# Hand-off of the third normalized activation between the vector, tensor and scalar engines in the batch-pipelined combine phase

A Trainium2 kernel in raw Bass, reviewed for correctness before it was run.

## The reference

~~~python
import numpy as np
import jax
import jax.numpy as jnp
def _softmax(x, axis=-1):
    return jax.nn.softmax(x, axis=axis)
def _gelu(x):
    return jax.nn.gelu(x, approximate=True)
def _silu(x):
    return jax.nn.silu(x)
def _sigmoid(x):
    return jax.nn.sigmoid(x)
def _layernorm(x, axis=-1, eps=1e-05):
    m = jnp.mean(x, axis=axis, keepdims=True)
    v = jnp.var(x, axis=axis, keepdims=True)
    return (x - m) / jnp.sqrt(v + eps)
def _scatter_add(tgt, idx, src, axis=0):
    return tgt.at[idx].add(src)
def _segment_sum(src, seg, n):
    return jax.ops.segment_sum(src, seg, n)
kernel_name = 'mk_xattn_ffn_d2_seqx_r4_0dec0f'
def setup_inputs(seed: int=0):
    np.random.seed(seed)
    _w = jnp.asarray
    def _rec_inputs():
        import jax
        import jax.numpy as jnp
        _rk = jax.random.key(seed)
        x = 7.22e-05 + 1 * jax.random.normal(jax.random.fold_in(_rk, 1), (4, 512, 512), jnp.float32)
        _lenS = 512 - jax.random.randint(jax.random.fold_in(_rk, 7), (4,), 0, max(1, 512 // 4) + 1, jnp.int32)
        _lenS2 = 512 - jax.random.randint(jax.random.fold_in(_rk, 8), (4,), 0, max(1, 512 // 4) + 1, jnp.int32)
        _ctx_1024P = jax.random.normal(jax.random.fold_in(_rk, 11), (4, 16, 256), jnp.float32)
        _ctx_1024c = jax.random.dirichlet(jax.random.fold_in(_rk, 511), 0.3 * jnp.ones((16,), jnp.float32), (4, 512))
        _ctx_1024t = jnp.einsum('bsk,bkd->bsd', _ctx_1024c, _ctx_1024P)
        _ctx_1024t = _ctx_1024t * jax.lax.rsqrt(jnp.mean(jnp.square(_ctx_1024t)) + 1e-12) * 0.953939
        ctx_1024 = 2.81802e-05 + 1.00001 * (_ctx_1024t + 0.3 * jax.random.normal(jax.random.fold_in(_rk, 611), (4, 512, 256), jnp.float32))
        return (x, ctx_1024)
    x, ctx_1024 = _rec_inputs()
    def _L0_xattn_setup():
        import jax, jax.numpy as jnp
        import numpy as np
        key = jax.random.key(seed)
        ks = jax.random.split(key, 6)
        B, L, N, C, D = (8, 128, 512, 256, 128)
        return {'teacher_logits': jax.random.normal(ks[0], (B, L, N), dtype=jnp.float32), 'teacher_features': jax.random.normal(ks[1], (B, N, C), dtype=jnp.float32), 'Wq': jax.random.normal(ks[2], (D, C), dtype=jnp.float32) * (1.0 / np.sqrt(C)), 'bq': jnp.zeros((D,), dtype=jnp.float32), 'Wk': jax.random.normal(ks[3], (D, C), dtype=jnp.float32) * (1.0 / np.sqrt(C)), 'bk': jnp.zeros((D,), dtype=jnp.float32)}
    _L0_xattn_all = _L0_xattn_setup()
    _L0_xattn_in = {k: v for k, v in _L0_xattn_all.items() if k in ('Wq', 'bq', 'Wk', 'bk')}
    del _L0_xattn_all
    def _L0_ffn_setup():
        import jax, jax.numpy as jnp
        import numpy as np
        B, T, D, F, E, K = (2, 256, 512, 192, 16, 2)
        key = jax.random.key(seed)
        k0, k1, k2, k3, k4 = jax.random.split(key, 5)
        scale = 0.02
        return {'x': jax.random.normal(k0, (B, T, D), dtype=jnp.float32), 'router_w': jax.random.normal(k1, (D, E), dtype=jnp.float32) * scale, 'gate_w': jax.random.normal(k2, (E, D, F), dtype=jnp.float32) * scale, 'up_w': jax.random.normal(k3, (E, D, F), dtype=jnp.float32) * scale, 'down_w': jax.random.normal(k4, (E, F, D), dtype=jnp.float32) * scale}
    _L0_ffn_all = _L0_ffn_setup()
    _L0_ffn_in = {k: v for k, v in _L0_ffn_all.items() if k in ('router_w', 'gate_w', 'up_w', 'down_w')}
    del _L0_ffn_all
    def _L1_xattn_setup():
        import jax, jax.numpy as jnp
        import numpy as np
        B_, L_, D_MODEL = (4, 512, 256)
        D_STATE, D_CONV, EXPAND = (16, 4, 2)
        D_INNER = EXPAND * D_MODEL
        DT_RANK = (D_MODEL + 15) // 16
        def silu(x):
            return x * jax.nn.sigmoid(x)
        key = jax.random.key(seed)
        ks = jax.random.split(key, 10)
        f32 = jnp.float32
        hidden_states = jax.random.normal(ks[0], (B_, L_, D_MODEL), dtype=f32)
        z = jax.random.normal(ks[1], (B_, D_INNER, L_), dtype=f32)
        in_proj_w = jax.random.normal(ks[2], (D_INNER, D_MODEL), dtype=f32) * 0.02
        conv_w = jax.random.normal(ks[3], (D_INNER, 1, D_CONV), dtype=f32) * 0.1
        conv_b = jax.random.normal(ks[4], (D_INNER,), dtype=f32) * 0.02
        x_proj_w = jax.random.normal(ks[5], (DT_RANK + 2 * D_STATE, D_INNER), dtype=f32) * 0.02
        dt_proj_w = jax.random.uniform(ks[6], (D_INNER, DT_RANK), dtype=f32, minval=-DT_RANK ** (-0.5), maxval=DT_RANK ** (-0.5))
        dt = jnp.exp(jax.random.uniform(ks[7], (D_INNER,), dtype=f32, minval=np.log(0.001), maxval=np.log(0.1)))
        dt_proj_b = jnp.log(jnp.expm1(dt))
        A_log = jnp.log(jnp.broadcast_to(jnp.arange(1, D_STATE + 1, dtype=f32), (D_INNER, D_STATE)))
        D = jnp.ones((D_INNER,), f32)
        return {'hidden_states': hidden_states, 'z': z, 'in_proj_w': in_proj_w, 'conv_w': conv_w, 'conv_b': conv_b, 'x_proj_w': x_proj_w, 'dt_proj_w': dt_proj_w, 'dt_proj_b': dt_proj_b, 'A_log': A_log, 'D': D}
    _L1_xattn_all = _L1_xattn_setup()
    _L1_xattn_in = {k: v for k, v in _L1_xattn_all.items() if k in ('in_proj_w', 'conv_w', 'conv_b', 'x_proj_w', 'dt_proj_w', 'dt_proj_b', 'A_log', 'D')}
    del _L1_xattn_all
    def _L1_ffn_setup():
        import jax, jax.numpy as jnp
        import numpy as np
        B, S, D = (2, 1024, 512)
        E, DFF = (8, 2048)
        TOP_K = 2
        key = jax.random.key(seed)
        ks = jax.random.split(key, 4)
        scale_in = 1.0 / np.sqrt(D)
        scale_ff = 1.0 / np.sqrt(DFF)
        return {'hidden_states': jax.random.normal(ks[0], (B, S, D), dtype=jnp.float32), 'gate_w': jax.random.normal(ks[1], (E, D), dtype=jnp.float32) * scale_in, 'w1': jax.random.normal(ks[2], (E, D, DFF), dtype=jnp.float32) * scale_in, 'b1': jnp.zeros((E, DFF), dtype=jnp.float32), 'w2': jax.random.normal(ks[3], (E, DFF, D), dtype=jnp.float32) * scale_ff, 'b2': jnp.zeros((E, D), dtype=jnp.float32)}
    _L1_ffn_all = _L1_ffn_setup()
    _L1_ffn_in = {k: v for k, v in _L1_ffn_all.items() if k in ('gate_w', 'w1', 'b1', 'w2', 'b2')}
    del _L1_ffn_all
    return {'x': x, 'ctx_1024': ctx_1024, 'L0_xattn_Wq': _L0_xattn_in['Wq'], 'L0_xattn_bq': _L0_xattn_in['bq'], 'L0_xattn_Wk': _L0_xattn_in['Wk'], 'L0_xattn_bk': _L0_xattn_in['bk'], 'L0_ffn_router_w': _L0_ffn_in['router_w'], 'L0_ffn_gate_w': _L0_ffn_in['gate_w'], 'L0_ffn_up_w': _L0_ffn_in['up_w'], 'L0_ffn_down_w': _L0_ffn_in['down_w'], 'L1_xattn_in_proj_w': _L1_xattn_in['in_proj_w'], 'L1_xattn_conv_w': _L1_xattn_in['conv_w'], 'L1_xattn_conv_b': _L1_xattn_in['conv_b'], 'L1_xattn_x_proj_w': _L1_xattn_in['x_proj_w'], 'L1_xattn_dt_proj_w': _L1_xattn_in['dt_proj_w'], 'L1_xattn_dt_proj_b': _L1_xattn_in['dt_proj_b'], 'L1_xattn_A_log': _L1_xattn_in['A_log'], 'L1_xattn_D': _L1_xattn_in['D'], 'L1_ffn_gate_w': _L1_ffn_in['gate_w'], 'L1_ffn_w1': _L1_ffn_in['w1'], 'L1_ffn_b1': _L1_ffn_in['b1'], 'L1_ffn_w2': _L1_ffn_in['w2'], 'L1_ffn_b2': _L1_ffn_in['b2']}
def reference(x, ctx_1024, L0_xattn_Wq, L0_xattn_bq, L0_xattn_Wk, L0_xattn_bk, L0_ffn_router_w, L0_ffn_gate_w, L0_ffn_up_w, L0_ffn_down_w, L1_xattn_in_proj_w, L1_xattn_conv_w, L1_xattn_conv_b, L1_xattn_x_proj_w, L1_xattn_dt_proj_w, L1_xattn_dt_proj_b, L1_xattn_A_log, L1_xattn_D, L1_ffn_gate_w, L1_ffn_w1, L1_ffn_b1, L1_ffn_w2, L1_ffn_b2):
    import jax
    import jax.numpy as jnp
    def _L0_xattn_ref(teacher_logits, teacher_features, Wq, bq, Wk, bk):
        import jax, jax.numpy as jnp
        import numpy as np
        query = jnp.einsum('bnc,dc->bnd', teacher_features, Wq) + bq
        key = jnp.einsum('bnc,dc->bnd', teacher_features, Wk) + bk
        energy = jnp.einsum('bnd,bmd->bnm', query, key)
        attention = jax.nn.softmax(energy, axis=-1)
        x_m = jnp.einsum('bln,bmn->blm', teacher_logits, attention)
        return x_m
    def _L0_ffn_ref(x, router_w, gate_w, up_w, down_w):
        import jax, jax.numpy as jnp
        import numpy as np
        B, T, D, F, E, K = (2, 256, 512, 192, 16, 2)
        scores = jnp.einsum('btd,de->bte', x, router_w).astype(jnp.float32)
        probs = jax.nn.softmax(scores, axis=-1)
        routing_weights, routing_idx = jax.lax.top_k(probs, K)
        routing_weights = routing_weights / jnp.sum(routing_weights, axis=-1, keepdims=True)
        routing_weights = routing_weights.astype(x.dtype)
        one_hot = jax.nn.one_hot(routing_idx, E, dtype=x.dtype)
        combine = jnp.einsum('btk,btke->bte', routing_weights, one_hot)
        g = jnp.einsum('btd,edf->ebtf', x, gate_w)
        u = jnp.einsum('btd,edf->ebtf', x, up_w)
        h = jax.nn.silu(g) * u
        expert_out = jnp.einsum('ebtf,efd->ebtd', h, down_w)
        out = jnp.einsum('ebtd,bte->btd', expert_out, combine)
        return out
    def _L1_xattn_ref(hidden_states, z, in_proj_w, conv_w, conv_b, x_proj_w, dt_proj_w, dt_proj_b, A_log, D):
        import jax, jax.numpy as jnp
        import numpy as np
        B_, L_, D_MODEL = (4, 512, 256)
        D_STATE, D_CONV, EXPAND = (16, 4, 2)
        D_INNER = EXPAND * D_MODEL
        DT_RANK = (D_MODEL + 15) // 16
        def silu(x):
            return x * jax.nn.sigmoid(x)
        Bsz, L, _ = hidden_states.shape
        d_inner, _, d_conv = conv_w.shape
        dt_rank = dt_proj_w.shape[1]
        d_state = A_log.shape[1]
        x = jnp.einsum('bld,ed->bel', hidden_states, in_proj_w)
        xc = jax.lax.conv_general_dilated(x, conv_w, window_strides=(1,), padding=[(d_conv - 1, 0)], feature_group_count=d_inner, dimension_numbers=('NCH', 'OIH', 'NCH'))
        x = silu(xc + conv_b[None, :, None])
        x_dbl = jnp.einsum('bdl,ed->bel', x, x_proj_w)
        dt_low, Bm, Cm = jnp.split(x_dbl, [dt_rank, dt_rank + d_state], axis=1)
        dt = jnp.einsum('brl,dr->bdl', dt_low, dt_proj_w)
        dt = jax.nn.softplus(dt + dt_proj_b[None, :, None])
        A = -jnp.exp(A_log)
        dt_t = jnp.moveaxis(dt, -1, 0)
        B_t = jnp.moveaxis(Bm, -1, 0)
        C_t = jnp.moveaxis(Cm, -1, 0)
        u_t = jnp.moveaxis(x, -1, 0)
        def step(state, inp):
            d, b, c, u = inp
            dA = jnp.exp(d[..., None] * A)
            state = state * dA + (d * u)[..., None] * b[:, None, :]
            y = jnp.einsum('bdn,bn->bd', state, c)
            return (state, y)
        state0 = jnp.zeros((Bsz, d_inner, d_state), x.dtype)
        _, ys = jax.lax.scan(step, state0, (dt_t, B_t, C_t, u_t))
        y = jnp.moveaxis(ys, 0, 2)
        y = y + D[None, :, None] * x
        y = y * silu(z)
        return jnp.swapaxes(y, 1, 2)
    def _L1_ffn_ref(hidden_states, gate_w, w1, b1, w2, b2):
        import jax, jax.numpy as jnp
        import numpy as np
        B, S, D = (2, 1024, 512)
        E, DFF = (8, 2048)
        TOP_K = 2
        b, s, d = hidden_states.shape
        x = hidden_states.reshape(-1, d)
        router_logits = x @ gate_w.T
        _, sel = jax.lax.top_k(router_logits.sum(axis=0), TOP_K)
        rw = jax.nn.softmax(router_logits[:, sel].astype(jnp.float32), axis=1)
        rw = rw.astype(x.dtype)
        w1s, b1s = (w1[sel], b1[sel])
        w2s, b2s = (w2[sel], b2[sel])
        h = jax.nn.gelu(jnp.einsum('nd,kdf->knf', x, w1s) + b1s[:, None, :])
        y = jnp.einsum('knf,kfd->knd', h, w2s) + b2s[:, None, :]
        out = jnp.einsum('nk,knd->nd', rw, y)
        return out.reshape(b, s, -1)
    x = x + _L0_xattn_ref(_layernorm(x, axis=-1), ctx_1024, L0_xattn_Wq, L0_xattn_bq, L0_xattn_Wk, L0_xattn_bk)
    x = x + _L0_ffn_ref(_layernorm(x, axis=-1), L0_ffn_router_w, L0_ffn_gate_w, L0_ffn_up_w, L0_ffn_down_w)
    x = x + _L1_xattn_ref(ctx_1024, _layernorm(x, axis=-1), L1_xattn_in_proj_w, L1_xattn_conv_w, L1_xattn_conv_b, L1_xattn_x_proj_w, L1_xattn_dt_proj_w, L1_xattn_dt_proj_b, L1_xattn_A_log, L1_xattn_D)
    x = x + _L1_ffn_ref(_layernorm(x, axis=-1), L1_ffn_gate_w, L1_ffn_w1, L1_ffn_b1, L1_ffn_w2, L1_ffn_b2)
    return x
_drawn_inputs = setup_inputs
def setup_inputs(seed=0):
    import zlib
    import numpy as np
    out = dict(_drawn_inputs(seed))
    spreads = {'L0_xattn_bq': (0.0, 0.1),
     'L0_xattn_bk': (0.0, 2.0),
     'L1_xattn_D': (1.0, 0.6),
     'L1_ffn_b1': (0.0, 0.408),
     'L1_ffn_b2': (0.0, 0.279)}
    factors = {'L0_ffn_router_w': 3.497,
     'L0_ffn_gate_w': 3.325,
     'L0_ffn_up_w': 3.277,
     'L0_ffn_down_w': 3.269,
     'L1_xattn_in_proj_w': 3.667,
     'L1_xattn_conv_w': 3.742,
     'L1_xattn_conv_b': 8.0,
     'L1_xattn_x_proj_w': 8.0,
     'L1_xattn_dt_proj_w': 8.0,
     'L1_xattn_dt_proj_b': 8.0,
     'L1_xattn_A_log': 8.0}
    for name, (base, spread) in spreads.items():
        noise = np.random.default_rng([zlib.crc32(name.encode()), seed]).standard_normal(out[name].shape)
        drawn = base * np.exp(spread * noise) if base else spread * noise
        out[name] = jnp.asarray(drawn.astype(out[name].dtype))
    for name, factor in factors.items():
        out[name] = (out[name] * factor).astype(out[name].dtype)
    return out
~~~

## The kernel before

This version failed with a data race:

~~~text
RaceCondition: Single-core race (core 0)
WRITE(ZN3) without proper synchronization with prior op READ(ZN3) which is PE instruction #1148, but this WRITE is only synchronized with PE instructions through #1147.
Prior Instruction I-6601 :  PE Matmult wait:S[xn3_ready]>=R[PE_tmp_6598] out=[dt.float32@bank4_set:[[512, 128], [1, 128]]] in=[dt.float32@ident_set:[[128, 128], [1, 128]], dt.float32@ZN3_set:[[2048, 128], [1, 128]]] start_tensor_calc=True stop_tensor_calc=True is_transpose=True tile_size=(128, 128) tile_position=(0, 0) 
Current Instruction I-5064 : DVE TensorScalarPtr wait:S[rstd3_ready]>=R[DVE_tmp_4989] out=[dt.float32@ZN3_set:[[2048, 128], [1, 512]]] in=[dt.float32@X3_set:[[2048, 128], [1, 512]], dt.float32@mv3_set:[[8, 128], [1, 1]], dt.float32@rstd3_set:[[4, 128], [1, 1]]] op0=AluOpType.subtract reverse0=False op1=AluOpType.mult reverse1=False apply_transpose=False is_tensor_scalar_addr=False is_scalar_tensor_tensor=False is_tensor_tensor_scan=False negate_second_output=False  update:S[xn3_ready]++1
~~~

Parts that the change does not touch are left out, as marked.

~~~python
from contextlib import ExitStack, contextmanager
import concourse.bass as bass
from concourse import mybir
ALU = mybir.AluOpType
ACT = mybir.ActivationFunctionType
AX = mybir.AxisListType.X
F32 = mybir.dt.float32
F32R = mybir.dt.float32r
I32 = mybir.dt.int32
U32 = mybir.dt.uint32
ds = bass.ds
P = 128
EPS = 1e-5
TOP = 2
DMA = 16
A_RING = 2
S_RING = 4
BC_RING = 4
GROUP = 4
AHEAD = 2
WQ = 4
class Steps:
# ... lines 23 to 40 left out
def build_program(nc, x, ctx, Wq, bq, Wk, bk, router_w, gate_w, up_w, down_w, in_w, conv_w, conv_b,
                  xp_w, dtp_w, dtp_b, A_log, D_skip, gate2_w, w1, b1, w2, b2, out):
    B, L, DM = x.shape
    C = ctx.shape[2]
    CK = C // P
    T = L // P
    NT = B * T
    K = DM // P
    E, _, F = gate_w.shape
    FH = F // 2
    NS = A_log.shape[1]
    DI = in_w.shape[0]
    DC = DI // P
    R = dtp_w.shape[1]
    TAPS = conv_w.shape[2]
    XD = R + 2 * NS
    E2, _, FF = w1.shape
    FT = FF // P
    SLOT_TILES = B * L * TOP // P + E
    SLOTS = SLOT_TILES * P
    assert DI == DM == L and SLOT_TILES == (B - 1) * NS and F == 2 * FH and TAPS == 4 and E == NS
    def dram(name, shape):
        return nc.dram_tensor(name, shape, F32, kind="Internal").ap()
# ... lines 64 to 72 left out
    with top:
        def sem(name):
            return top.enter_context(nc.semaphore(name))
        def sb(stack, name, shape, dt=F32):
            return stack.enter_context(nc.sbuf_tensor(name, shape, dt))
        PS = [top.enter_context(nc.psum_tensor(f"bank{i}", [P, 512], F32)) for i in range(8)]
# ... lines 79 to 92 left out
        DT = sb(a, "DT", [P, B, DC, L])
        DTU = sb(a, "DTU", [P, B, DC, L])
        ctxT = sb(a, "ctxT", [P, CK, B * L])
        U = sb(a, "U", [P, DC, L])
# ... lines 97 to 106 left out
        SC = sb(a, "SC", [P, NT, E])
# ... lines 108 to 121 left out
        XP = sb(s, "XP", [P, DC, L + TAPS - 1])
        XH = sb(s, "XH", [P, DC, L])
        TH = sb(s, "TH", [P, DC, L])
        ZZ = sb(s, "ZZ", [P, DC, L])
        WW = sb(s, "WW", [P, DC, L])
        ND = sb(s, "ND", [P, DC, L])
        RL = sb(s, "RL", [P, DC, L])
# ... lines 129 to 135 left out
        S = [sb(m, f"S{i}", [P, DC, L]) for i in range(S_RING)]
# ... lines 137 to 139 left out
        XB = sb(q, "XB", [P, T, DM])
        XN = sb(q, "XN", [P, T, DM])
        XNT = sb(q, "XNT", [P, K, L])
        ATT = sb(q, "ATT", [P, K, L])
        PR = sb(q, "PR", [P, T, L])
        QKT = sb(q, "QKT", [P, 2, L])
# ... lines 146 to 154 left out
        IF = sb(r, "IF", [P, TOP, NT])
        OH = sb(r, "OH", [P, TOP, NT, E])
        MM = sb(r, "MM", [P, NT, E])
        PX = sb(r, "PX", [P, NT + 1, E])
        PO = sb(r, "PO", [P, NT, E])
        PSEL = sb(r, "PSEL", [P, TOP, NT, E])
# ... lines 161 to 176 left out
        WGU = [sb(f, f"WGU{i}", [P, K, 2, F]) for i in range(2)]
        WD = [sb(f, f"WD{i}", [FH, 2, DM]) for i in range(2)]
        XG = [sb(f, f"XG{i}", [P, DM]) for i in range(2)]
        XGT = [sb(f, f"XGT{i}", [P, K, P]) for i in range(2)]
        gcol = [sb(f, f"gcol{i}", [P, 1], I32) for i in range(2)]
        TG = [sb(f, f"TG{i}", [P, F]) for i in range(2)]
        GG = [sb(f, f"GG{i}", [P, F]) for i in range(2)]
        HH = [sb(f, f"HH{i}", [P, F]) for i in range(2)]
        HT = [sb(f, f"HT{i}", [FH, 2, P]) for i in range(2)]
        YT = [sb(f, f"YT{i}", [P, DM]) for i in range(2)]
# ... lines 187 to 194 left out
        ZN = sb(g, "ZN", [P, T, DM])
        ZT = sb(g, "ZT", [P, T, DM])
# ... lines 197 to 216 left out
        XS = sb(h, "XS", [P, K, L])
        XSH = sb(h, "XSH", [P, K, L], F32R)
        XSL = sb(h, "XSL", [P, K, L], F32R)
        HF = [sb(h, f"HF{i}", [P, L]) for i in range(2)]
        HFH = [sb(h, f"HFH{i}", [P, L], F32R) for i in range(2)]
        HFL = [sb(h, f"HFL{i}", [P, L], F32R) for i in range(2)]
        O = sb(h, "O", [P, T, DM])
# ... lines 224 to 321 left out
        xn3_ready = sem("xn3_ready")
        t3_ready = sem("t3_ready")
        t3_copied = sem("t3_copied")
        xt3_stored = sem("xt3_stored")
# ... lines 326 to 374 left out
        NAT_LOADS = 14
        block = top.enter_context(nc.Block())
        @block.sync
        def _(sp):
# ... lines 379 to 457 left out
            sp.wait_ge(y_ready, B * DC)
            sp.sem_inc(x3_stored, DMA)
            sp.sem_inc(xt3_stored, DMA)
            load_x1(0)
            sp.wait_ge(x2_ready, T)
# ... lines 463 to 475 left out
            FQ = FF // WQ
# ... lines 477 to 496 left out
        def _(pool):
# ... lines 498 to 526 left out
            def scatter(k, t):
                pool.indirect_dma_start(
                    out=slot_dram, out_offset=bass.IndirectOffsetOnAxis(ap=pos[:, k, t:t + 1], axis=0),
                    in_=tokid[:, t:t + 1], in_offset=None).then_inc(slots_set, DMA)
            pool.sem_inc(dbu_ready, BC_RING)
            def dbu(b, n):
                group = b * (NS // GROUP) + n // GROUP
# ... lines 534 to 620 left out
        def _(act):
# ... lines 622 to 654 left out
                    act.activation(QKT[:, w, :], PS[6 + w][:], ACT.Identity, bias=qkb[:, w:w + 1]).then_inc(qk_copied, 1)
                for t in range(T):
                    copy_t(b * 12 + (t + 1), XNT[:, :, t * P:(t + 1) * P], t)
                for t in range(T):
                    act.wait_ge(nneg_ready, b * T + (t + 1))
                    act.activation(PR[:, t, :], PS[6 + t % 2][:], ACT.Exp, bias=nneg[:, t:t + 1],
                                   accum_out=rsum[:, t:t + 1]).then_inc(exp_ready, 1)
                for t in range(T):
                    copy_t(b * 12 + (T + t + 1), ATT[:, :, t * P:(t + 1) * P], t)
                for t in range(T):
                    copy_t(b * 12 + (2 * T + t + 1), XNT[:, :, t * P:(t + 1) * P], t)
            act.wait_ge(diff_ready, 1)
            act.activation(ex[:], diff[:], ACT.Exp).then_inc(ex_ready, 1)
            def decay(b, n):
                u = b * NS + n
                wait_apart(act, scan_done, u + 1)
                for c in range(DC):
                    ins = act.activation(
                        dA[n % A_RING][:, c, 1:], DT[:, ds(b, 1), c, 1:].rearrange("p b l -> p (b l)"),
                        ACT.Exp, scale=negA[:, c, n:n + 1])
                ins.then_inc(da_ready, 1)
            def copy_xg(j0, n):
                j = j0 + n
                act.wait_ge(xgt_ready, j + 3)
                act.copy(XGT[n % 2][:], PS[4][:].rearrange("p (k t) -> p k t", k=K)).then_inc(xgt_copied, 1)
            def tanh_g(j0, n):
                act.wait_ge(up_ready, j0 + (n + 3))
                act.activation(TG[n % 2][:], PS[5][:, 0:F], ACT.Tanh, scale=0.5).then_inc(tg_ready, 1)
            def copy_ht(j0, n):
                act.wait_ge(ht_ready, j0 + (n + 1))
                act.copy(HT[n % 2][:], PS[6][0:FH, 0:2 * P].rearrange("p (k t) -> p k t", k=2)).then_inc(ht_copied, 1)
            def copy_y(j0, n):
                j = j0 + n
                act.wait_ge(down_ready, j + 3)
                act.wait_ge(yt_stored, j * DMA + DMA)
                act.copy(YT[n % 2][:], PS[7][:]).then_inc(yt_ready, 1)
            def store_y(j0, n):
                j = j0 + n
                act.wait_ge(yt_ready, j + 2)
                act.dma_start(y_dram[ds(j * P, P), :], YT[n % 2][:]).then_inc(yt_stored, DMA)
            act.wait_ge(dt_ready, B)
            act.wait_ge(scan_done, A_RING)
            for n in range(NS):
                decay(0, n)
            act.wait_ge(slots_ready, 1)
            act.sem_inc(yt_ready, 1)
            act.sem_inc(yt_stored, DMA)
            def mixture_steps(b, last):
                j0 = b * NS - NS
                for n in range(NS):
                    if n + AHEAD < NS:
                        decay(b, n + AHEAD)
                    elif not last:
                        decay(b + 1, n + AHEAD - NS)
                    copy_ht(j0, n)
                    if n + 2 < NS:
                        copy_xg(j0, n + 2)
                    elif not last:
                        copy_xg(j0 + NS, n + 2 - NS)
                    if n + 1 < NS:
                        tanh_g(j0, n + 1)
                    elif not last:
                        tanh_g(j0 + NS, 0)
                    copy_y(j0, n)
                    store_y(j0, n)
            copy_xg(0, 0)
            tanh_g(0, 0)
            copy_xg(0, 1)
            for n in range(AHEAD):
                decay(1, n)
            with act.Fori(1, B - 1) as b:
                mixture_steps(b, False)
            mixture_steps(B - 1, True)
            def silu_z(b):
                for c in range(DC):
                    act.wait_ge(zn_ready, b * DC + (c + 1))
                    act.activation(ZT[:, c, :], ZN[:, c, :], ACT.Silu).then_inc(zt_ready, 1)
            def combine_act(b, ahead):
                if ahead:
                    silu_z(b + 1)
                act.wait_ge(xt3_stored, b * DMA + DMA)
                for t in range(T):
                    act.wait_ge(t3_ready, b * T + (t + 1))
                    act.copy(XT3[:, :, t * P:(t + 1) * P],
                             PS[4 + t % 2][:].rearrange("p (k c) -> p k c", k=K)).then_inc(t3_copied, 1)
                wait_apart(act, lg_ready, b + 1)
                act.copy(logits[:, ds(b * T, T), :],
                         PS[6][:, 0:T * E2].rearrange("p (t e) -> p t e", t=T)).then_inc(lg_copied, 1)
            silu_z(0)
            with act.Fori(0, B - 1) as b:
                combine_act(b, 1)
            combine_act(B - 1, 0)
            act.wait_ge(lme_ready, 1)
            act.activation(lsel[:], lsel[:], ACT.Exp).then_inc(lexp_ready, 1)
            act.wait_ge(b1_t, 1)
            act.copy(b1T[:], PS[6][:, 0:TOP * FT].rearrange("p (k f) -> p k f", k=TOP)).then_inc(b1_ready, 1)
            act.wait_ge(b1_ready, 1)
            with act.Fori(0, B) as tb:
                with act.Fori(0, TOP) as e:
                    it = act.snap(tb * (TOP * FT) + e * FT)
                    def split(f):
                        if f % (FT // WQ) == 0:
                            act.wait_ge(wq_loaded[f // (FT // WQ)], e * (2 * DMA) + 2 * DMA)
                        act.wait_ge(up2_ready, it + (f + 1))
                        act.copy(W1H[f % 2][:], W1R[:, ds(e, 1), :, f * P:(f + 1) * P].rearrange(
                            "p e k f -> p (e k) f")).then_inc(w1h_ready, 1)
                        act.wait_ge(down2_done, it + (f + 1))
                        act.copy(W2H[f % 2][:], W2R[:, ds(e, 1), f, :].rearrange("p e d -> p (e d)")
                                 ).then_inc(w2h_ready, 1)
                    def gelu(f):
                        wait_apart(act, up2_ready, it + (f + 3))
                        act.activation(HF[f % 2][:], PS[4 + f % 2][:], ACT.Gelu_apprx_tanh,
                                       bias=b1T[:, ds(e, 1), f:f + 1].rearrange("p e f -> p (e f)")).then_inc(hf_ready, 1)
                    split(0)
                    for f in range(FT):
                        if f + 1 < FT:
                            split(f + 1)
                        gelu(f)
        @block.vector
        def _(dve):
            step = Steps(dve, dve_step)
            dve.wait_ge(nat_loaded, NAT_LOADS * DMA)
            dve.tensor_scalar(halfW[:], convW[:], 0.5, None, ALU.mult).then_inc(small_ready, 1)
            dve.tensor_scalar(halfB[:], convB[:], 0.5, None, ALU.mult).then_inc(small_ready, 1)
            dve.wait_ge(small_ready, 3)
            with step.loop(B, 3 * DC + 2) as b:
                for c in range(DC):
                    dve.wait_ge(xp_ready, b * DC + (c + 1))
                    step.mark(dve.tensor_scalar(XH[:, c, :], XP[:, c, TAPS - 1:], halfW[:, c, TAPS - 1:TAPS],
                                                halfB[:, c:c + 1], ALU.mult, ALU.add))
                for j in range(TAPS - 1):
                    for c in range(DC):
                        if c == 0:
                            step.wait()
                        ins = dve.scalar_tensor_tensor(XH[:, c, :], XP[:, c, j:j + L], halfW[:, c, j:j + 1],
                                                       XH[:, c, :], ALU.mult, ALU.add)
                        if j < TAPS - 2:
                            step.mark(ins)
                ins.then_inc(xh_ready, 1)
                dve.wait_ge(th_ready, b + 1)
                dve.scalar_tensor_tensor(U[:], TH[:], 1.0, XH[:], ALU.add, ALU.mult).then_inc(u_ready, 1)
                for c in range(DC):
                    dve.wait_ge(dtp_ready, b * DC + (c + 1))
                    dve.tensor_scalar(RL[:, c, :], PS[c][:], dtB[:, c:c + 1], 0.0, ALU.add, ALU.max).then_inc(r_ready, 1)
                dve.wait_ge(z_ready, b + 1)
                dve.tensor_scalar(WW[:], ZZ[:], 1.0, None, ALU.add).then_inc(w_ready, 1)
                dve.wait_ge(w_ready, b * 2 + 1)
                dve.scalar_tensor_tensor(ND[:], WW[:], 1.0, ZZ[:], ALU.subtract, ALU.subtract).then_inc(w_ready, 1)
                dve.wait_ge(w_ready, b * 2 + 2)
                step.mark(dve.tensor_tensor(RL[:], RL[:], ND[:], ALU.subtract))
                dve.wait_ge(ln_ready, b + 1)
                step.wait()
                step.mark(dve.tensor_tensor(DT[:, ds(b, 1)].rearrange("p b c l -> p (b c) l"), RL[:], TH[:], ALU.add))
                step.wait()
                (dve.tensor_tensor(DTU[:, ds(b, 1)].rearrange("p b c l -> p (b c) l"),
                                            DT[:, ds(b, 1)].rearrange("p b c l -> p (b c) l"), U[:], ALU.mult)).then_inc(dt_ready, 1)
                dve.wait_ge(u_spilled, b * DMA + DMA)
            def layernorm(src, dst, count, ready, got, done):
                for t in range(T):
                    ins = dve.bn_stats(stats[:, t, :], src[:, t, :])
                step.mark(ins)
                step.wait(apart=wait_apart)
                for t in range(T):
                    ins = dve.bn_aggr(mv[:, t, :], stats[:, t, :])
                step.mark(ins)
# ... lines 820 to 910 left out
            for i in range(A_RING):
                ins = dve.memset(dA[i][:, :, 0:1], 0.0)
                ins.then_inc(scan_done, 1)
            dve.sem_inc(hc_ready, BC_RING)
            dve.sem_inc(added, GROUP - 1)
            def scan(b, n):
                u = b * NS + n
# ... lines 918 to 928 left out
                    dve.wait_ge(hc_ready, u + (BC_RING + 1))
                    if n % GROUP > 1:
                        dve.wait_ge(added, (b * (NS // GROUP) + n // GROUP) * (GROUP - 1) + (GROUP - 2 + n % GROUP))
                    dve.tensor_tensor(s_[:], s_[:], S[n % S_RING - 1][:], ALU.add).then_inc(added, 1)
            def take_y(b):
                dve.wait_ge(s_summed, b * (NS // GROUP) + (NS // GROUP + 1))
                dve.wait_ge(ul_loaded, b * DMA + DMA)
                for c in range(DC):
                    dve.scalar_tensor_tensor(DTU[:, ds(b, 1), c, :].rearrange("p b l -> p (b l)"), U[:, c, :],
                                             skip[:, c:c + 1], PS[c][:], ALU.mult, ALU.add).then_inc(y_ready, 1)
            def silu_h(j0, n):
                dve.wait_ge(tg_ready, j0 + (n + 1))
                dve.scalar_tensor_tensor(GG[n % 2][:], TG[n % 2][:], 1.0, PS[5][:, 0:F], ALU.add,
                                         ALU.mult).then_inc(gg_ready, 1)
                dve.wait_ge(gg_ready, j0 + (n + 1))
                dve.scalar_tensor_tensor(HH[n % 2][:], GG[n % 2][:], 0.5, PS[5][:, F:2 * F], ALU.mult,
                                         ALU.mult).then_inc(hh_ready, 1)
            for n in range(NS):
                scan(0, n)
                if n == NS - 4:
                    dve.wait_ge(slots_t, 1)
                    dve.tensor_copy(slot_tok[:], PS[6][:, 0:SLOT_TILES]).then_inc(slots_ready, 1)
            take_y(0)
            def mixture_steps(b, last):
                j0 = b * NS - NS
                for n in range(NS):
                    if n + 1 < NS:
                        scan(b, n + 1)
                        silu_h(j0, n + 1)
                    elif not last:
                        take_y(b)
                        scan(b + 1, 0)
                        silu_h(j0 + NS, 0)
                    else:
                        take_y(b)
            scan(1, 0)
            silu_h(0, 0)
            with dve.Fori(1, B - 1) as b:
                mixture_steps(b, False)
            mixture_steps(B - 1, True)
            def statistics(src, norm, ready):
                stats, mv, vare, _ = norm
                for t in range(T):
                    ins = dve.bn_stats(stats[:, t, :], src[:, t, :])
                step.mark(ins)
                step.wait(apart=wait_apart)
                for t in range(T):
                    ins = dve.bn_aggr(mv[:, t, :], stats[:, t, :])
                step.mark(ins)
                step.wait()
                dve.tensor_scalar(vare[:].rearrange("p (t o) -> p t o", o=1), mv[:, :, 1:2], EPS, None,
                                  ALU.add).then_inc(ready, 1)
            def normalized(dst, src, norm, got, count, done):
                _, mv, _, rstd = norm
                dve.wait_ge(got, count)
                for t in range(T):
                    dve.tensor_scalar(dst[:, t, :], src[:, t, :], mv[:, t, 0:1], rstd[:, t:t + 1],
                                      ALU.subtract, ALU.mult).then_inc(done, 1)
            def add_first(b):
                dve.wait_ge(x1_loaded, b * DMA + DMA)
                dve.wait_ge(y_loaded[0], b * (T * DMA) + T * DMA)
                for t in range(T):
                    dve.scalar_tensor_tensor(X1[:, t, :], Y1[:, t, :], rwt[:, 0, ds(b * T + t, 1)], X1[:, t, :],
                                             ALU.mult, ALU.add).then_inc(part_ready, 1)
            def add_second(b):
                dve.wait_ge(y_loaded[1], b * (T * DMA) + T * DMA)
                for t in range(T):
                    dve.wait_ge(part_ready, b * T + (t + 1))
                    dve.scalar_tensor_tensor(X2[:, t, :], Y2[:, t, :], rwt[:, 1, ds(b * T + t, 1)], X1[:, t, :],
                                             ALU.mult, ALU.add).then_inc(x2_ready, 1)
                dve.wait_ge(x2_ready, b * T + T)
                statistics(X2, norm, var2_ready)
            def combine(b, ahead):
                dve.wait_ge(x3_stored, b * DMA + DMA)
                for t in range(T):
                    dve.wait_ge(gt_ready, b * T + (t + 1))
                    dve.tensor_tensor(X3[:, t, :], PS[t][:], X2[:, t, :], ALU.add).then_inc(x3_ready, 1)
                dve.wait_ge(x3_ready, b * T + T)
                statistics(X3, norm3, var3_ready)
                if ahead > 0:
                    add_second(b + 1)
                    normalized(ZN, X2, norm, rstd2_ready, b + 2, zn_ready)
                normalized(ZN3, X3, norm3, rstd3_ready, b + 1, xn3_ready)
                if ahead > 1:
                    add_first(b + 2)
                dve.wait_ge(xn3_ready, b * T + T)
            add_first(0)
            add_second(0)
            normalized(ZN, X2, norm, rstd2_ready, 1, zn_ready)
            add_first(1)
            with step.loop(B - 2, 4) as b:
                combine(b, 2)
            combine(B - 2, 1)
            combine(B - 1, 0)
            dve.wait_ge(lg_copied, B)
            dve.wait_ge(lsum_ready, 1)
            do(dve.tensor_copy(lsum[:], PS[7][:, 0:E2]))
            do(dve.max(lmax[:], lsum[:]))
            dve.max_index(lidx[:], lmax[:], lsum[:]).then_inc(lidx_ready, 1)
            dve.wait_ge(lidx_ready, 1)
            do(dve.tensor_copy(lidf[:], lidx[:, 0:TOP]))
            for k in range(TOP):
                ins = dve.tensor_scalar(loh[:, k, :], iota_e[:, 0:E2], lidf[:, k:k + 1], None, ALU.is_equal)
            do(ins)
            for k in range(TOP):
                ins = dve.tensor_tensor(ltmp[:, k], logits[:], loh[:, k:k + 1, :].to_broadcast([P, NT, E2]), ALU.mult)
            do(ins)
            for k in range(TOP):
                ins = dve.tensor_reduce(lsel[:, k, :].rearrange("p (t o) -> p t o", o=1), ltmp[:, k], AX, ALU.add)
            do(ins)
            do(dve.tensor_tensor(lme[:], lsel[:, 0, :], lsel[:, 1, :], ALU.max))
            dve.tensor_tensor(lsel[:], lsel[:], lme[:].rearrange("p (o t) -> p o t", o=1).to_broadcast([P, TOP, NT]),
                              ALU.subtract).then_inc(lme_ready, 1)
            dve.wait_ge(lexp_ready, 1)
            do(dve.tensor_tensor(lden[:], lsel[:, 0, :], lsel[:, 1, :], ALU.add))
            do(dve.reciprocal(lme[:], lden[:]))
            dve.tensor_tensor(rwf[:], lsel[:], lme[:].rearrange("p (o t) -> p o t", o=1).to_broadcast([P, TOP, NT]),
                              ALU.mult).then_inc(rwf_ready, 1)
            dve.sem_inc(y2_added, 1)
            with dve.Fori(0, B) as tb:
                dve.wait_ge(xs_loaded, tb * DMA + DMA)
                dve.wait_ge(up2_ready, tb * (TOP * FT) + 2)
                dve.tensor_copy(XSH[:], XS[:]).then_inc(xsh_ready, 1)
                dve.wait_ge(xsh_ready, tb + 1)
                dve.tensor_tensor(XSL[:], XS[:], XSH[:].bitcast(F32), ALU.subtract).then_inc(xs_split, 1)
                with dve.Fori(0, TOP) as e:
                    it = dve.snap(tb * (TOP * FT) + e * FT)
                    for f in range(FT):
                        dve.wait_ge(hf_ready, it + (f + 1))
                        dve.tensor_copy(HFH[f % 2][:], HF[f % 2][:]).then_inc(hfh_ready, 1)
                        dve.wait_ge(hfh_ready, it + (f + 1))
                        dve.tensor_tensor(HFL[f % 2][:], HF[f % 2][:], HFH[f % 2][:].bitcast(F32),
                                          ALU.subtract).then_inc(hfl_ready, 1)
                    dve.wait_ge(o_loaded, tb * DMA + DMA)
                    dve.wait_ge(b1_loaded, 2 * TOP * DMA)
                    for t in range(T):
                        w = rwf[:, ds(e, 1), ds(tb * T + t, 1)].rearrange("p e t -> p (e t)")
                        dve.scalar_tensor_tensor(O[:, t, :], b2b[:, ds(e, 1), :].rearrange("p e d -> p (e d)"), w,
                                                 O[:, t, :], ALU.mult, ALU.add).then_inc(ob_ready, 1)
                    dve.wait_ge(down2_done, it + (FT + 2))
                    for t in range(T):
                        w = rwf[:, ds(e, 1), ds(tb * T + t, 1)].rearrange("p e t -> p (e t)")
                        dve.wait_ge(ob_ready, tb * (TOP * T) + e * T + (t + 1))
                        ins = dve.scalar_tensor_tensor(O[:, t, :], PS[t][:], w, O[:, t, :], ALU.mult, ALU.add)
                    ins.then_inc(y2_added, 1)
                    dve.wait_ge(y2_added, tb * TOP + e + 2)
        @block.tensor
        def _(pe):
            pe.wait_ge(nat_loaded, NAT_LOADS * DMA)
            pe.wait_ge(const_ready, 2)
            for i, (srcs, parts_in, parts, dst) in enumerate(setup):
                if i >= 2:
                    pe.wait_ge(set_c, i - 1)
                if i == len(setup) - 2 * B:
                    pe.wait_ge(ctx_loaded, DMA)
                w = dst.shape[1] // len(srcs)
                for k, src in enumerate(srcs):
                    ins = pe.transpose(PS[4 + i % 2][0:parts, k * w:(k + 1) * w], src, ident[0:parts_in, 0:parts_in])
                ins.then_inc(set_t, 1)
            pe.wait_ge(set_c, len(setup))
            with pe.Fori(0, B) as b:
                for c in range(DC):
                    for k in range(CK):
                        ins = pe.matmul(PS[c][:], inT[:, k, c * P:(c + 1) * P], ctxT[:, k, ds(b * L, L)],
                                        start=(k == 0), stop=(k == CK - 1))
# ... lines 1094 to 1151 left out
            pe.matmul(PS[5][:, 0:NT * E], ones[:], MM[:].rearrange("p t e -> p (t e)"), start=True,
                      stop=True).then_inc(rank_ready, 1)
            pe.sem_inc(s_summed, 1)
            pe.sem_inc(xgt_ready, 2)
            pe.sem_inc(up_ready, 2)
            pe.sem_inc(down_ready, 2)
            def add_group(b, n):
                pe.wait_ge(added, (b * (NS // GROUP) + n // GROUP) * (GROUP - 1) + 2 * (GROUP - 1))
# ... lines 1160 to 1164 left out
            def turn_x(j0, n):
                xg = XG[n % 2][:].rearrange("p (q k) -> p k q", k=K)
                pe.wait_ge(xg_loaded[n % 2], block_of(j0, DMA) + (n // 2 + 1) * DMA)
                if not (isinstance(j0, int) and j0 + n == 0):
                    pe.wait_ge(xgt_copied, j0 + n)
                for k in range(K):
                    ins = pe.transpose(PS[4][:, k * P:(k + 1) * P], xg[:, k, :], ident[:])
                ins.then_inc(xgt_ready, 1)
            def up(j0, n):
                pe.wait_ge(xgt_copied, j0 + (n + 1))
                pe.wait_ge(gu_loaded[n % 2], block_of(j0, 2 * DMA) + (n // 2 + 1) * 2 * DMA)
                for k in range(K):
                    ins = pe.matmul(PS[5][:, 0:2 * F], XGT[n % 2][:, k, :],
                                    WGU[n % 2][:, k].rearrange("p g f -> p (g f)"), start=(k == 0), stop=(k == K - 1))
                ins.then_inc(up_ready, 1)
            def turn_h(j0, n):
                hh = HH[n % 2][:].rearrange("p (q k) -> p k q", k=2)
                pe.wait_ge(hh_ready, j0 + (n + 1))
                for k in range(2):
                    ins = pe.transpose(PS[6][0:FH, k * P:(k + 1) * P], hh[:, k, :], ident[:])
                ins.then_inc(ht_ready, 1)
            def down(j0, n):
                pe.wait_ge(ht_copied, j0 + (n + 1))
                pe.wait_ge(wd_loaded[n % 2], block_of(j0, DMA) + (n // 2 + 1) * DMA)
                pe.wait_ge(yt_ready, j0 + (n + 1))
                for k in range(2):
                    ins = pe.matmul(PS[7][:], HT[n % 2][:, k, :], WD[n % 2][:, k, :], start=(k == 0), stop=(k == 1))
                ins.then_inc(down_ready, 1)
            def block_of(j0, per):
                return j0 * (per // 2)
            def mixture_steps(b, last):
                j0 = b * NS - NS
                for n in range(NS):
                    turn_h(j0, n)
                    if n + 2 < NS:
                        turn_x(j0, n + 2)
                    elif not last:
                        turn_x(j0 + NS, n + 2 - NS)
                    if n + 1 < NS:
                        up(j0, n + 1)
                    elif not last:
                        up(j0 + NS, 0)
                    down(j0, n)
                    if n % GROUP == GROUP - 1:
                        add_group(b, n)
            for n in range(NS):
                if n % GROUP == GROUP - 1:
                    add_group(0, n)
                if n == NS - 5:
                    pe.wait_ge(slots_loaded, DMA)
                    pe.transpose(PS[6][:, 0:SLOT_TILES], slotf[:], ident[0:SLOT_TILES, 0:SLOT_TILES]).then_inc(slots_t, 1)
            pe.wait_ge(slots_ready, 1)
            turn_x(0, 0)
            up(0, 0)
            turn_x(0, 1)
            with pe.Fori(1, B - 1) as b:
                mixture_steps(b, False)
            mixture_steps(B - 1, True)
            def turn_gated(b):
                for c in range(DC):
                    pe.wait_ge(gate_ready, b * DC + (c + 1))
                    for t in range(T):
                        ins = pe.transpose(PS[t][:, c * P:(c + 1) * P], ZT[:, c, t * P:(t + 1) * P], ident[:])
                        if c == DC - 1:
                            ins.then_inc(gt_ready, 1)
            def combine_pe(b, ahead):
                if ahead:
                    pe.wait_ge(x3_ready, b * T + T)
                    turn_gated(b + 1)
                for t in range(T):
                    pe.wait_ge(xn3_ready, b * T + (t + 1))
                    if t >= 2:
                        pe.wait_ge(t3_copied, b * T + (t - 1))
                    four_transposes(ZN3[:, t, :], t, t3_ready)
                pe.wait_ge(t3_copied, b * T + T)
                for t in range(T):
                    for k in range(K):
                        ins = pe.matmul(PS[6][:, t * E2:(t + 1) * E2], XT3[:, k, t * P:(t + 1) * P], gate2T[:, k, :],
                                        start=(k == 0), stop=(k == K - 1))
                ins.then_inc(lg_ready, 1)
                pe.wait_ge(lg_copied, b + 1)
            pe.wait_ge(y_ready, B * DC)
            turn_gated(0)
            with pe.Fori(0, B - 1) as b:
                combine_pe(b, 1)
            combine_pe(B - 1, 0)
            pe.wait_ge(lg_copied, B)
            for t in range(NT):
                ins = pe.matmul(PS[7][:, 0:E2], ones[:], logits[:, t, :], start=(t == 0), stop=(t == NT - 1))
            ins.then_inc(lsum_ready, 1)
            pe.wait_ge(b1_loaded, 2 * TOP * DMA)
            for k in range(TOP):
                ins = pe.transpose(PS[6][:, k * FT:(k + 1) * FT], b1n[:, k, :], ident[0:FT, 0:FT])
            ins.then_inc(b1_t, 1)
            pe.sem_inc(up2_ready, 2)
            pe.sem_inc(down2_done, 2)
            with pe.Fori(0, B) as tb:
                wait_apart(pe, xs_split, tb + 1)
                with pe.Fori(0, TOP) as e:
                    it = pe.snap(tb * (TOP * FT) + e * FT)
                    def up(f):
                        pe.wait_ge(w1l_ready, it + (f + 1))
                        for k in range(K):
                            for i, (w, v) in enumerate(((W1H, XSH), (W1H, XSL), (W1L, XSH))):
                                ins = pe.matmul(PS[4 + f % 2][:], w[f % 2][:, k, :], v[:, k, :],
                                                start=(k == 0 and i == 0), stop=(k == K - 1 and i == 2))
                        ins.then_inc(up2_ready, 1)
                    def down(f):
                        pe.wait_ge(hfl_ready, it + (f + 1))
                        pe.wait_ge(w2l_ready, it + (f + 1))
                        if f == 0:
                            pe.wait_ge(y2_added, tb * TOP + e + 1)
                        for t in range(T):
                            for i, (u_, w) in enumerate(((HFH, W2H), (HFH, W2L), (HFL, W2H))):
                                ins = pe.matmul(PS[t][:], u_[f % 2][:, t * P:(t + 1) * P], w[f % 2][:],
                                                start=(f == 0 and i == 0), stop=(f == FT - 1 and i == 2))
                        ins.then_inc(down2_done, 1)
                    up(0)
                    for f in range(FT):
                        if f + 1 < FT:
                            up(f + 1)
                        down(f)
_INS = ['x', 'ctx_1024', 'L0_xattn_Wq', 'L0_xattn_bq', 'L0_xattn_Wk', 'L0_xattn_bk', 'L0_ffn_router_w',
        'L0_ffn_gate_w', 'L0_ffn_up_w', 'L0_ffn_down_w', 'L1_xattn_in_proj_w', 'L1_xattn_conv_w',
        'L1_xattn_conv_b', 'L1_xattn_x_proj_w', 'L1_xattn_dt_proj_w', 'L1_xattn_dt_proj_b', 'L1_xattn_A_log',
        'L1_xattn_D', 'L1_ffn_gate_w', 'L1_ffn_w1', 'L1_ffn_b1', 'L1_ffn_w2', 'L1_ffn_b2']
def kernel(**inputs):
    import numpy as _np
    import concourse.bacc as _bacc
    from concourse import mybir as _mybir
    from concourse.bass_utils import run_bass_kernel_spmd as _run
    nc = _bacc.Bacc("TRN2", target_bir_lowering=False, num_devices=1)
    arrays, args = {}, []
    for name in _INS:
        a = _np.ascontiguousarray(inputs[name])
        arrays[f"in_{name}"] = a
        args.append(nc.dram_tensor(f"in_{name}", a.shape, _mybir.dt.from_np(a.dtype), kind="ExternalInput").ap())
    args.append(nc.dram_tensor("out_x", inputs["x"].shape, _mybir.dt.float32, kind="ExternalOutput").ap())
    build_program(nc, *args)
    r = _run(nc, [arrays], core_ids=[0])
    return r.results[0]["out_x"]
~~~

## The change

The combine phase runs one batch ahead. The vector engine normalizes X3 into the single buffer `ZN3`, the tensor engine transposes it into banks 4 and 5, and the scalar engine copies the transposes to `XT3`. The change makes the vector engine wait, before it refills `ZN3`, until the tensor engine has finished the previous batch's transposes. It does so with the existing semaphore `t3_ready`, primed with `T` increments so that one formula covers the first batch too. The scalar engine's waits move up by the same `T`.

~~~diff
--- before.py
+++ after.py
@@ -733,9 +733,9 @@
                 if ahead:
                     silu_z(b + 1)
                 act.wait_ge(xt3_stored, b * DMA + DMA)
                 for t in range(T):
-                    act.wait_ge(t3_ready, b * T + (t + 1))
+                    act.wait_ge(t3_ready, b * T + (T + t + 1))
                     act.copy(XT3[:, :, t * P:(t + 1) * P],
                              PS[4 + t % 2][:].rearrange("p (k c) -> p k c", k=K)).then_inc(t3_copied, 1)
                 wait_apart(act, lg_ready, b + 1)
                 act.copy(logits[:, ds(b * T, T), :],
@@ -1007,8 +1007,9 @@
                 statistics(X3, norm3, var3_ready)
                 if ahead > 0:
                     add_second(b + 1)
                     normalized(ZN, X2, norm, rstd2_ready, b + 2, zn_ready)
+                dve.wait_ge(t3_ready, b * T + T)
                 normalized(ZN3, X3, norm3, rstd3_ready, b + 1, xn3_ready)
                 if ahead > 1:
                     add_first(b + 2)
                 dve.wait_ge(xn3_ready, b * T + T)
@@ -1243,8 +1244,9 @@
                                         start=(k == 0), stop=(k == K - 1))
                 ins.then_inc(lg_ready, 1)
                 pe.wait_ge(lg_copied, b + 1)
             pe.wait_ge(y_ready, B * DC)
+            pe.sem_inc(t3_ready, T)
             turn_gated(0)
             with pe.Fori(0, B - 1) as b:
                 combine_pe(b, 1)
             combine_pe(B - 1, 0)
~~~

## The check

The check is the build for the chip, then a run in the instruction-level simulator with its race detector on. The run must end, and the outputs must be finite and agree with the reference within bounds. The ways it can end:

A. it passes
B. a data race: two accesses to the same memory (SBUF, PSUM or DRAM) that nothing orders, a PSUM bank conflict among them
C. a semaphore race: a wait that different increments can meet, or an increment or clear that is not ordered with a wait and can change what the wait sees
D. deadlock or hang: instructions wait on each other for ever, whether the build finds the cycle, the simulator stops, or the run times out
E. NaN or inf turns up in an output or on the way
F. wrong values: finite, but they differ from the reference by more than the check allows
G. a read of memory that was never written or still holds another tile's data, or an access out of bounds
H. the build refuses the kernel: no space, an operand or instruction that the hardware rules do not allow, or a check of the builder such as low-precision accumulation
I. the chip stops the program with an error

## The review, before the run

Sizes used: B = 4, T = DC = K = 4, E2 = 8.

**ZN3, the reported race.** DVE writes it in `normalized(ZN3, ...)`, and PE reads it in `four_transposes(ZN3[:, t, :], t, t3_ready)`. DVE reaches batch 1 through `gt_ready`. PE issues `turn_gated(b + 1)` before batch b's ZN3 transposes, so `gt_ready` did not cover them.

The new line is `dve.wait_ge(t3_ready, b * T + T)`. PE first adds T, then one per transpose group.
- b=0 needs 4, which the priming supplies.
- b=1 needs 8, so all four groups of batch 0 are done.
- b=2 needs 12 and b=3 needs 16.

Each value is reached only by the last group of the batch before. The wait stands ahead of all four writes.

**Scalar waits.** `act.wait_ge(t3_ready, b * T + (T + t + 1))` gives 5..8 for batch 0 and 17..20 for batch 3. The final count is 4 + 16 = 20. No shown waiter keeps the old numbering. A waiter in the omitted lines would be off by four, but the `XT3` store would naturally use `t3_copied`.

**Semaphore order.** Every visible increment of `t3_ready` comes from PE, with the priming first in program order. `pe.sem_inc(up2_ready, 2)` followed by matmul increments is the same pattern.

**Deadlock.** When DVE blocks in batch b it has already produced `x3_ready`, `var3_ready`, `x2_ready` and `zn_ready` for that step. The awaited transposes of b-1 need four things:
- `x3_ready` of b-1, already given.
- `gate_ready` of b, already met, because DVE has passed `gt_ready` of b.
- `xn3_ready` of b-1, which DVE waited for at the end of the previous `combine`.
- `t3_copied`, which needs ACT to be past `silu_z(b)` (its `zn_ready` came in b-1) and `xt3_stored` to cover the store of b-2.

None of these needs the blocked DVE write. At b=0 PE primes after `y_ready`, which DVE finished earlier.

**XT3.** ACT rewrites it after `xt3_stored` for the DMA reader. For the PE reader, `wait_apart(act, lg_ready, b + 1)` in the previous batch orders it.

**Banks 4 and 5.** From t=2, PE waits `t3_copied` at `b * T + (t - 1)`. It waits for all four copies before the logits, so the next batch's t=0 and t=1 are covered.

**Bank 6.** `lg_ready` and `lg_copied` alternate strictly. Each start/stop group over k closes before the next opens in that bank.

**Banks 0–3.** PE waits `x3_ready` at `b * T + T` before `turn_gated(b + 1)`. DVE waits `gt_ready` per t.

**ZN, ZT, X2.** ACT rewrites ZT only after `zn_ready`, which DVE raises after all `gt_ready` of the batch, hence after PE's ZT reads. DVE's ZN rewrite follows the chain zn, zt, gate, gt. X2 is rewritten after `x3_ready`.

**mv3, rstd3, vare3.** The closing `dve.wait_ge(xn3_ready, b * T + T)` orders the DVE reads before the next statistics. `rstd3_ready` orders the reader of `vare3`.

**Step counts.** `step.loop(B - 2, 4)` matches two `statistics` calls of two marks each. The new wait adds no mark.

**Later phase.**
- Split buffers wait two iterations back, through `up2_ready` and `down2_done` primed by 2.
- HF and HFH reuse is ordered because `down(f - 2)` precedes `up(f)` on PE.
- Banks 0–3 are held by `y2_added`.

**Shapes, reads, numerics.** No operand, layout or dtype changes, and no new uninitialised read. Values should follow the design already in place.

**Least trusted place.** It is the part of the run after the old failure point: later combine batches, then the final FFN with its omitted SP and Pool halves and buffer overlays. The earlier run stopped in batch 1, so it proved nothing about them. The visible waits close there too, so a remaining fault would most likely be a second unordered reuse in omitted code.

Chances: A 0.75, B 0.11, C 0.02, D 0.04, E 0.01, F 0.04, G 0.01, H 0.01, I 0.01.

Forecast: A.

## The result

The version passed the check.

## Why

**The reported race.** `ZN3` is a single buffer. DVE fills it in `normalized(ZN3, X3, norm3, rstd3_ready, b + 1, xn3_ready)`, and PE reads it in `four_transposes(ZN3[:, t, :], t, t3_ready)`.

The failing run can be placed. Both instructions wait on a register value (`R[DVE_tmp_4989]`, `R[PE_tmp_6598]`), which fits loop bodies rather than the unrolled tail calls. `step.loop(B - 2, 4)` has two trips, batches 0 and 1, and batch 0 has no earlier read of `ZN3`. So the refill is batch 1's and the read is batch 0's.

Before the change, the only semaphore raised by PE in the code shown that DVE's `combine` waited on was `gt_ready`. In `combine_pe`, `turn_gated(b + 1)` stands before the `ZN3` transposes, so `gt_ready` stops just short of them. "only synchronized with PE instructions through #1147", with the read at #1148, fits that.

**The counts.** With T = 4, PE adds 4 once by `pe.sem_inc(t3_ready, T)`, then 1 per transposed tile, as ACT's waits imply (`four_transposes` itself is left out). `dve.wait_ge(t3_ready, b * T + T)` asks for 4, 8, 12 and 16. The first is the priming; each other is reached only by the last group of the batch before. One wait ahead of all four writes is therefore enough.

**The scalar engine.** `act.wait_ge(t3_ready, b * T + (T + t + 1))` asks for 5 to 8 in batch 0 and 17 to 20 in batch 3. The total is 4 + 16 = 20, so the last wait is met exactly.

**No cycle.** In DVE's order, `x3_ready`, the statistics and `zn_ready` come before the new wait, and `xn3_ready` comes after it. In PE's order, the transposes of batch b−1 come before anything that needs `xn3_ready` of batch b. DVE at batch b waits for those older transposes. Besides the `x3_ready`, `gate_ready` and `xt3_stored` steps that the review lists, they need `xn3_ready` of b−1, already given, and copies by ACT, whose `silu_z(b)` needs `zn_ready` given during batch b−1.

**Small slips that would break it (none run).**
- Without the priming, DVE stands at its wait for 4 before its first `xn3_ready`, and PE stands at `pe.wait_ge(xn3_ready, b * T + (t + 1))` before its first `t3_ready`: a hang.
- With the old ACT wait, the priming alone would meet 1 to 4. ACT would copy banks 4 and 5 with nothing ordering it after the batch 0 transposes.
- With `b * T` in the DVE wait, batch 1 would ask for 4, which the priming gives, and the race would remain.

**What the evidence settles.** The two versions differ only in these three places. The earlier one raced and this one passed, so together they supplied the missing order. No run leaves one of them out, so each one's share rests on counting. The pass also covers the later batches and the last feed-forward phase, including the SP and Pool code that is left out above, but does not show which lines order them. It gives no margin on the value bounds.

## On a chip

The pass shows semaphore order and values in the simulator's model; no run on a chip is shown. The Trainium skill's page "ScalarE: Activation LUTs" says the functions are piecewise cubics with a per-function error budget, so how the `Exp`, `Tanh`, `Silu` and `Gelu_apprx_tanh` results compare with the bounds on silicon stays open.

## The review in hindsight

The forecast was right. Two steps decided it: the counts "b=1 needs 8, so all four groups of batch 0 are done", and the deadlock check that listed what the awaited transposes need and closed with "None of these needs the blocked DVE write". Checking the scalar waits against the final total of 20 closed, for the waiters shown, the other risk, that priming would release a reader early; the review left a waiter in omitted lines open.

One statement was given without its proof: "The earlier run stopped in batch 1". It holds, but it had to be counted from the register-valued waits, the two trips of `step.loop(B - 2, 4)`, and the absence of any read of `ZN3` before batch 0's.

The share left for a second race in code left out above was reasonable, since the earlier run had ended before the later combine batches and the last feed-forward phase were reached.

## What to carry to other kernels

When a buffer with one copy is refilled each trip, check that the writer waits for the reader's last access, not for a semaphore the reader raises earlier in its own order. When a semaphore is primed so that one formula covers the first trip, shift every other waiter by the same amount and compare the last wait with the total. Then list what the awaited work itself needs, and make sure none of it, directly or through another engine, comes after the new wait on the waiting engine.
